# A change to a kernel

A Trainium2 kernel in raw Bass. Each change is traced through the code before it is run; then its result is given, and at the end why.

## The inputs

From the reference program:

~~~python
kernel_name = 'mk_sandwich_d2_jaxref_r8_cc9c5e'
~~~

The reference program's inputs, by name, type and shape:

~~~text
L0_attn_x: float32 [4, 1024, 128]
L0_attn_qkv_w: float32 [128, 384]
L0_attn_qkv_b: float32 [384]
L0_attn_out_w: float32 [128, 128]
L0_attn_out_b: float32 [128]
L0_attn_g_attn: float32 [128]
L0_attn_b_attn: float32 [128]
L0_attn_g1: float32 [128]
L0_attn_b1: float32 [128]
L0_attn_g2: float32 [128]
L0_attn_b2: float32 [128]
L0_attn_w_ctx: float32 [128, 128]
L0_attn_w_x: float32 [128, 128]
L0_attn_b_inl: float32 [128]
L0_attn_ff_w1: float32 [128, 512]
L0_attn_ff_b1: float32 [512]
L0_attn_ff_w2: float32 [512, 128]
L0_attn_ff_b2: float32 [128]
L0_ffn_Wg: float32 [128, 8]
L0_ffn_bg: float32 [8]
L0_ffn_W1: float32 [8, 128, 512]
L0_ffn_b1: float32 [8, 512]
L0_ffn_W2: float32 [8, 512, 128]
L0_ffn_b2: float32 [8, 128]
L1_attn_norm_w: float32 [128]
L1_attn_norm_b: float32 [128]
L1_attn_in_proj_w: float32 [128, 512]
L1_attn_conv_w: float32 [256, 4]
L1_attn_conv_b: float32 [256]
L1_attn_x_proj_w: float32 [256, 96]
L1_attn_dt_proj_w: float32 [64, 256]
L1_attn_dt_proj_b: float32 [256]
L1_attn_A_log: float32 [256, 16]
L1_attn_D_param: float32 [256]
L1_attn_out_proj_w: float32 [256, 128]
L1_ffn_g_info: float32 [12, 2, 128]
L1_ffn_W_qkv: float32 [128, 384]
L1_ffn_W_proj: float32 [128, 128]
L1_ffn_b_proj: float32 [128]
~~~

## The kernel

This version passes the check below. Parts that the changes do not touch are left out, as marked.

~~~python
from contextlib import ExitStack
import concourse.bass as bass
from concourse import mybir
F32 = mybir.dt.float32
BF16 = mybir.dt.bfloat16
ALU = mybir.AluOpType
ACT = mybir.ActivationFunctionType
AX = mybir.AxisListType
P = 128
B, S, D = 4, 1024, 128
CH = 512
H, HD = 16, 8
SCALE = float(HD) ** -0.5
GH = 4
GROUPS = B * H // GH
SLOTS_Q = (0, 0, 0, 1, 1, 2)
SLOTS_K = (0, 1, 2, 0, 1, 0)
NS = len(SLOTS_Q)
HROWS = 64
R_MASK = NS * HD
R_MAX = R_MASK + 2
R_END = R_MAX + 3
NEG = -1.0e30
QT = S // P
REG = 5
XQ = 32
FF = 512
E = 8
DI, DS, DR, KC = 256, 16, 64, 4
CI = DI // P
STEPS = 8
EPS = 1e-5
COLS = {}
for _name, _n in (("q_b", 1), ("k_b", 1), ("out_b", 1), ("g_attn", 1), ("b_attn", 1), ("g1", 1), ("b1", 1),
                  ("g2", 1), ("b2", 1), ("b_inl", 1), ("ff_b1", FF // P), ("ff_b2", 1), ("moe_b1", E * FF // P),
                  ("moe_b2", E), ("norm_w", 1), ("norm_b", 1), ("conv_w", CI * KC), ("conv_b", CI), ("dt_b", CI),
                  ("A_log", CI * DS), ("D_param", CI), ("q_gate", 1), ("proj_b", 1), ("part12", 1), ("part2", 1)):
    COLS[_name] = (sum(n for _, n in COLS.values()), _n)
NCOLS = sum(n for _, n in COLS.values())
def build(nc, a, out):
    scratch_q = nc.dram_tensor("scratch_q", [B * H, HROWS, S], BF16).ap()
    scratch_k = nc.dram_tensor("scratch_k", [B * H, HROWS, S], BF16).ap()
    scratch_o = nc.dram_tensor("scratch_o", [B, H // GH, P, S], F32).ap()
    scratch_x = nc.dram_tensor("scratch_x", [B, H // GH, P, XQ], F32).ap()
    with ExitStack() as ctx:
        def sb(name, shape, dt=F32):
            return ctx.enter_context(nc.sbuf_tensor(name, shape, dt))
        phase_sems = []
        def sem(name):
            phase_sems.append(nc.alloc_semaphore(name))
            return phase_sems[-1]
        def end_phase():
            nc.clear_and_free_semaphores(phase_sems)
            phase_sems.clear()
            nc.all_engine_barrier()
        x_res = sb("x_res", [P, B * S])
        h0 = sb("h0", [P, B * S])
        v_tok = sb("v_tok", [P, B * QT * D])
        w = {}
        for name, shape, dt in (
                ("cols", [P, NCOLS], F32), ("qkv_w", [P, 3 * D], F32), ("v_bias", [P, CH], F32),
                ("out_w", [P, H // GH, D], F32), ("w_ctx", [P, D], F32), ("w_x", [P, D], F32),
                ("ff_w1", [P, FF], F32), ("ff_w2", [P, FF // P, D], F32), ("Wg", [P, E], F32), ("bg", [P, CH // P * E], F32),
                ("W1", [P, E, FF], F32), ("W2", [P, E, FF // P, D], F32), ("in_proj_w", [P, 2 * DI], F32),
                ("x_proj_dt", [P, CI, DR], F32), ("x_proj_bc", [P, CI, 3 * 2 * DS], F32), ("dt_proj_w", [DR, DI], F32),
                ("out_proj_w", [P, CI, D], F32), ("qkv2_w", [P, 3 * D], F32), ("proj_w", [P, H // GH, D], F32),
                ("ident", [P, P], F32), ("mean_w", [P, P], F32), ("den_sel", [P, P], F32),
                ("head_sel", [P, H], F32), ("head_back", [H, P], F32), ("sim_sum", [H, P], F32), ("iota", [P, CH // P, E], F32),
                ("ident_b", [P, P], BF16), ("mask_qk", [P, P], BF16), ("mask_kq", [P, P], BF16),
                ("exp_sel", [E, E, P], BF16), ("bc_sel", [6 * DS, 2 * DS, P], BF16)):
            w[name] = sb("w_" + name, shape, dt)
        def col(name, i=0):
            at = COLS[name][0] + i
            return w["cols"][:, at:at + 1]
        eps_col = sb("eps_col", [P, 1])
        a_neg = sb("a_neg", [P, CI * DS])
        q_gate_sel = sb("q_gate_sel", [P, H])
        gate_tmp = sb("gate_tmp", [P, 4])
        bc_parts = sb("bc_parts", [6 * DS, S], BF16)
        m_cat = sb("m_cat", [P, 2, 40])
        m_col = sb("m_col", [P, P])
        m_neg = sb("m_neg", [40, 2, P])
        m_parts = sb("m_parts", [40, 2, 3, P], BF16)
        qx = sb("qx", [P, 2, 2, XQ], BF16)
        small = sb("small", [P, 2, 160])
        onehot_b = sb("onehot_b", [E, 2, CH], BF16)
        NWK = 21
        work = sb("work", [P, NWK, S])
        ps = ctx.enter_context(nc.psum_tensor("ps", [P, 8, CH], F32))
        def chunks(slot):
            return [work[:, slot, c * CH:(c + 1) * CH] for c in range(2)]
        def bank(c, i):
            return ps[:, 4 * c + i, :]
        XR, DEV, SQ, RSTD, NRM = (chunks(i) for i in range(5))
        CTX, XA, XS, CW, GV, TT_ = (chunks(i) for i in range(5, 11))
        OL = [work[:, 11 + 2 * c:13 + 2 * c, :].rearrange("p a n -> p (a n)").rearrange("p (g n) -> p g n", g=4)
              for c in range(2)]
        HID = [work[:, 15 + 2 * c:17 + 2 * c, :].rearrange("p a n -> p (a n)").rearrange("p (m n) -> p m n", m=4)
               for c in range(2)]
        XIN = [work[:, 12, c * CH:(c + 1) * CH].rearrange("p (t f) -> p t f", t=4) for c in range(2)]
        QK32 = [work[:, 5 + c, :].rearrange("p (a n) -> p a n", a=2) for c in range(2)]
        REST = [work[:, 7 + c, :].rearrange("p (a n) -> p a n", a=2) for c in range(2)]
        PARTS = [work[:, 9:12, :].rearrange("p a n -> p (a n)")[:, 1536 * c:1536 * (c + 1)].bitcast(BF16)
                 .rearrange("p (t a n) -> p t a n", t=3, a=2) for c in range(2)]
        MOE_Y, ACC = chunks(5), chunks(6)
        XN = chunks(13)
        CONV = work[:, 17:20, :].rearrange("p a n -> p (a n)")[:, 0:CI * (KC - 1 + S)].rearrange("p (i n) -> p i n", i=CI)
        def norm_sems(tag):
            return {k: sem(f"{tag}_{k}") for k in ("mean", "centred", "squared", "var", "log", "rstd", "out", "affine")}
        def norm_pe(pe, s, n, src, ready):
            for c in range(2):
                ready(pe, c)
                nc.tensor.matmul(bank(c, 0), w["mean_w"][:, :], src[c], start=True, stop=True).then_inc(s["mean"], 1)
            for c in range(2):
                pe.wait_ge(s["squared"], n + c)
                nc.tensor.matmul(bank(c, 0), w["mean_w"][:, :], SQ[c], start=True, stop=True).then_inc(s["var"], 1)
        def norm_act(act, s, n):
            for c in range(2):
                act.wait_ge(s["centred"], n + c)
                nc.scalar.activation(SQ[c], DEV[c], ACT.Square).then_inc(s["squared"], 1)
            for c in range(2):
                act.wait_ge(s["var"], n + c)
                nc.scalar.activation(RSTD[c], bank(c, 0), ACT.Ln, bias=eps_col[:, :]).then_inc(s["log"], 1)
                act.wait_ge(s["log"], n + c)
                nc.scalar.activation(RSTD[c], RSTD[c], ACT.Exp, scale=-0.5).then_inc(s["rstd"], 1)
        def norm_dve(dve, s, n, src, dst, gain=None, shift=None, n_affine=None):
            for c in range(2):
                dve.wait_ge(s["mean"], n + c)
                nc.vector.tensor_tensor(DEV[c], src[c], bank(c, 0), ALU.subtract).then_inc(s["centred"], 1)
            for c in range(2):
                dve.wait_ge(s["rstd"], n + c)
                nc.vector.tensor_tensor(dst[c], DEV[c], RSTD[c], ALU.mult).then_inc(s["out"], 1)
                if gain:
                    dve.wait_ge(s["out"], n + c)
                    nc.vector.tensor_scalar(dst[c], dst[c], col(gain), col(shift), ALU.mult,
                                            ALU.add).then_inc(s["affine"], 1)
        def qkv_sems(tag):
            d = {k: sem(f"{tag}_{k}") for k in ("qk", "v", "qk_sb", "part1", "rest", "part2", "part3", "v_kept")}
            d["stored"] = [sem(f"{tag}_stored{c}") for c in range(2)]
            return d
        def qkv_pe(pe, s, n, weights, src, ready):
            for c in range(2):
                ready(pe, c)
                for i in range(2):
                    mm = nc.tensor.matmul(bank(c, 1 + i), weights[:, i * D:(i + 1) * D], src[c], start=True, stop=True)
                mm.then_inc(s["qk"], 1)
                for t in range(CH // P):
                    mm = nc.tensor.matmul(ps[:, 4 * c + 3, t * P:(t + 1) * P], src[c][:, t * P:(t + 1) * P],
                                          weights[:, 2 * D:3 * D], start=True, stop=True)
                mm.then_inc(s["v"], 1)
        def qkv_act(act, s, n, biased):
            for c in range(2):
                act.wait_ge(s["qk"], n + c)
                for i, name in enumerate(("q_b", "k_b")):
                    bias = col(name) if biased else 0.0
                    nc.scalar.activation(QK32[c][:, i, :], bank(c, 1 + i), ACT.Identity,
                                         bias=bias).then_inc(s["qk_sb"], 1)
                act.wait_ge(s["qk_sb"], 2 * (n + c))
                nc.scalar.copy(PARTS[c][:, 0, :, :], QK32[c]).then_inc(s["part1"], 1)
            for c in range(2):
                act.wait_ge(s["rest"], n + c)
                nc.scalar.copy(PARTS[c][:, 1, :, :], REST[c]).then_inc(s["part2"], 1)
        def qkv_dve(dve, s, n, b, biased):
            for c in range(2):
                dve.wait_ge(s["v"], n + c)
                dst = v_tok[:, bass.ds(b * S + c * CH, CH)]
                if biased:
                    ins = nc.vector.tensor_tensor(dst, bank(c, 3), w["v_bias"][:, :], ALU.add)
                else:
                    ins = nc.vector.tensor_scalar(dst, bank(c, 3), 1.0, None, ALU.mult)
                ins.then_inc(s["v_kept"], 1)
                dve.wait_ge(s["part1"], n + c)
                nc.vector.tensor_tensor(REST[c], QK32[c], PARTS[c][:, 0, :, :], ALU.subtract).then_inc(s["rest"], 1)
            for c in range(2):
                dve.wait_ge(s["part2"], n + c)
                nc.vector.tensor_tensor(PARTS[c][:, 2, :, :], REST[c], PARTS[c][:, 1, :, :],
                                        ALU.subtract).then_inc(s["part3"], 1)
        def qkv_store(sp, s, n, b):
            for c in range(2):
                sp.wait_ge(s["part3"], n + c)
                for i, (dram, slots) in enumerate(((scratch_q, SLOTS_Q), (scratch_k, SLOTS_K))):
                    for k, part in enumerate(slots):
                        sp.dma_start(dram[bass.ds(b * H, H), k * HD:(k + 1) * HD, c * CH:(c + 1) * CH],
                                     PARTS[c][:, part, i, :]).then_inc(s["stored"][c], 16)
        STORED = 2 * NS * 16
        QP = [work[:, i, :].bitcast(BF16).rearrange("p (r n) -> p r n", r=2) for i in range(2)]
        KP = [work[:, 2 + i, :].bitcast(BF16).rearrange("p (r n) -> p r n", r=2) for i in range(2)]
        VP = [work[:, 4 + i, :].rearrange("p (k j d) -> p k j d", k=QT, j=GH) for i in range(2)]
        EB = [work[:, 6 + i, :].rearrange("p (a n) -> p a n", a=2) for i in range(4)]
        OS, RD, ONT = chunks(10), chunks(11), chunks(12)
        SX = work[:, 13, 0:3 * XQ].rearrange("p (a n) -> p a n", a=3)
        SA = [ps[:, i, :] for i in range(2)]
        SB = [ps[:, 2 + 2 * i:4 + 2 * i, :] for i in range(2)]
        OB = [ps[:, 6 + i, :] for i in range(2)]
        def attention(tag, causal):
            NX = 0 if causal else 1
            s1 = []
            for j in range(GH):
                for qt in range(QT):
                    for half in range(2):
                        width = min(CH, P * (qt + 1) - CH * half) if causal else CH
                        if width > 0:
                            s1.append((j, qt, half, width, causal and width == P * (qt + 1) - CH * half))
            s1 += [("x", None, half, CH, False) for half in range(2)] * NX
            NU = len(s1)
            assert NU % 2 == 0
            s2 = []
            for qh in range(2):
                for kc in range(QT):
                    for pr in range(2):
                        off = max(0, P * kc - CH * qh) if causal else 0
                        if off < CH:
                            s2.append((qh, kc, pr, off, causal and P * kc >= CH * qh))
            last = [max(i for i, u in enumerate(s2) if u[0] == qh) for qh in range(2)]
            lastk = [max(u[1] for u in s2 if u[0] == qh) for qh in range(2)]
            s2 += [("x", None, None, 0, False)] * NX
            NV = len(s2)
            NO = 2 + NX
            DELAY = 5
            sems = {k: sem(f"{tag}_{k}") for k in (
                "scores1", "scores1_read", "max", "m_ready", "m_turned", "m_chain", "m_split",
                "v_ready", "scores2", "exp_done", "pv_done", "o_sb", "den", "inv", "normed", "o_free")}
            loaded = [sem(f"{tag}_loaded{p}") for p in range(2)]
            m_rows = [sem(f"{tag}_m_rows{p}") for p in range(2)]
            o_stored = [sem(f"{tag}_o_stored{q}") for q in range(NO)]
            LOAD = 16 * (2 * GH + 2 * GH * NX)
            MROWS = 16 * (3 * GH + 3 * GH * NX)
            def heads(j):
                return 64 * (j % 2), j // 2
            def sp_load(sp, gi, p):
                for j in range(GH):
                    r, pr = heads(j)
                    sp.dma_start(QP[p][r:r + R_MAX, pr, :], scratch_q[gi * GH + j, 0:R_MAX, :]).then_inc(loaded[p], 16)
                    sp.dma_start(KP[p][r:r + R_END, pr, :], scratch_k[gi * GH + j, 0:R_END, :]).then_inc(loaded[p], 16)
                    if NX:
                        sp.dma_start(qx[r:r + R_MASK, p, pr, :],
                                     scratch_q[gi * GH + j, 0:R_MASK, 0:XQ]).then_inc(loaded[p], 16)
                        sp.dma_start(qx[r + R_MASK:r + R_MAX, p, pr, :], a["x_rows"]).then_inc(loaded[p], 16)
            def sp_rows(sp, gi, p):
                sp.wait_ge(sems["m_split"], gi + 1)
                for j in range(GH):
                    r, pr = heads(j)
                    for t in range(3):
                        sp.dma_start(QP[p][r + R_MAX + t:r + R_MAX + t + 1, pr, :],
                                     m_parts[QT * j:QT * j + QT, p, t, :]).then_inc(m_rows[p], 16)
                        if NX:
                            sp.dma_start(qx[r + R_MAX + t:r + R_MAX + t + 1, p, pr, :],
                                         m_parts[32:33, p, t, XQ * j:XQ * j + XQ]).then_inc(m_rows[p], 16)
            def sp_store(sp, gi):
                for q in range(2):
                    sp.wait_ge(sems["normed"], gi * NO + q + 1)
                    dst = scratch_o.rearrange("b g p n -> (b g) p n")[gi, :, q * CH:(q + 1) * CH]
                    sp.dma_start(dst, ONT[q]).then_inc(o_stored[q], 16)
                if NX:
                    sp.wait_ge(sems["normed"], gi * NO + 3)
                    sp.dma_start(scratch_x.rearrange("b g p n -> (b g) p n")[gi, :, :], SX[:, 2, :]).then_inc(o_stored[2], 16)
            def pe_max(pe, gi, p, k, u):
                base = gi * (NU + 1)
                if u == 0:
                    pe.wait_ge(loaded[p], k * LOAD)
                pe.wait_ge(sems["scores1_read"], base + 1 + max(0, u - 1))
                if u == NU:
                    pe.wait_ge(sems["m_ready"], gi + 1)
                    nc.tensor.transpose(SA[0][:, 0:P], m_col[:, :], w["ident"][:, :]).then_inc(sems["m_turned"], 1)
                    return
                j, qt, half, width, diag = s1[u]
                dst = SA[u % 2]
                if j == "x":
                    pe.wait_ge(loaded[p], LOAD)
                    for j in range(GH):
                        r, pr = heads(j)
                        mm = nc.tensor.matmul(dst[32 * j:32 * j + XQ, :], qx[r:r + R_MAX, p, pr, :],
                                              KP[p][r:r + R_MAX, pr, half * CH:(half + 1) * CH], start=True, stop=True)
                    mm.then_inc(sems["scores1"], 1)
                    return
                r, pr = heads(j)
                mm = nc.tensor.matmul(dst[:, 0:width], QP[p][r:r + R_MAX, pr, qt * P:(qt + 1) * P],
                                      KP[p][r:r + R_MAX, pr, half * CH:half * CH + width], start=True, stop=not diag)
                if diag:
                    mm = nc.tensor.matmul(dst[:, width - P:width], w["ident_b"][:, :], w["mask_qk"][:, :],
                                          start=False, stop=True)
                mm.then_inc(sems["scores1"], 1)
            def pe_scores(pe, gi, p, k, v):
                base = gi * NV
                if v == 0:
                    pe.wait_ge(m_rows[p], k * MROWS)
                pe.wait_ge(sems["exp_done"], base + 1 + max(0, v - 1))
                qh, kc, pr, off, diag = s2[v]
                dst = SB[v % 2]
                if qh == "x":
                    for kc in range(QT):
                        for j in range(GH):
                            r, pr = heads(j)
                            mm = nc.tensor.matmul(dst[:, j % 2, XQ * (2 * kc + pr):XQ * (2 * kc + pr + 1)], KP[p][r:r + R_END, pr, kc * P:(kc + 1) * P],
                                                  qx[r:r + R_END, p, pr, :], start=True, stop=True)
                    mm.then_inc(sems["scores2"], 1)
                    return
                for i in range(2):
                    r = 64 * i
                    mm = nc.tensor.matmul(dst[:, i, off:CH], KP[p][r:r + R_END, pr, kc * P:(kc + 1) * P],
                                          QP[p][r:r + R_END, pr, qh * CH + off:(qh + 1) * CH], start=True, stop=not diag)
                    if diag:
                        mm = nc.tensor.matmul(dst[:, i, off:off + P], w["ident_b"][:, :], w["mask_kq"][:, :],
                                              start=False, stop=True)
                mm.then_inc(sems["scores2"], 1)
            def pe_values(pe, gi, p, v):
                if v == 0:
                    pe.wait_ge(sems["v_ready"], gi + 1)
                pe.wait_ge(sems["exp_done"], gi * NV + v + 2)
                qh, kc, pr, off, _ = s2[v]
                if qh == "x":
                    pe.wait_ge(sems["o_free"], o_need(gi, 2))
                    for kc in range(QT):
                        for j in range(GH):
                            at = XQ * (2 * kc + j // 2)
                            mm = nc.tensor.matmul(OB[0][32 * j:32 * j + 32, 0:XQ], VP[p][:, kc, j, :],
                                                  EB[v % 4][:, j % 2, at:at + XQ],
                                                  start=(kc == 0), stop=(kc == QT - 1))
                    mm.then_inc(sems["pv_done"], 1)
                    return
                if kc == 0 and pr == 0:
                    pe.wait_ge(sems["o_free"], o_need(gi, qh))
                for i in range(2):
                    j = 2 * pr + i
                    mm = nc.tensor.matmul(OB[qh][32 * j:32 * j + 32, off:CH], VP[p][:, kc, j, :], EB[v % 4][:, i, off:CH],
                                          start=(kc == 0), stop=(kc == lastk[qh]))
                mm.then_inc(sems["pv_done"], 1)
            def pe_den(pe, gi, o):
                pe.wait_ge(sems["o_sb"], gi * NO + o + 1)
                dst, src = (OB[0][:, 0:XQ], SX[:, 0, :]) if o == 2 else (OB[o], OS[o])
                nc.tensor.matmul(dst, w["den_sel"][:, :], src, start=True, stop=True).then_inc(sems["den"], 1)
            def o_need(gi, o):
                return gi * NO + ((NO if NX else 1), 2, NO + 1)[o]
            def due(v):
                return max(0, -(-NU * (v - DELAY + 1) // (NV - DELAY)))
            def pe_step(pe, gi, p, k, ahead):
                u = 0
                pe_scores(pe, gi, p, k, 0)
                pe_scores(pe, gi, p, k, 1)
                for v in range(NV):
                    while ahead and u < due(v):
                        pe_max(pe, gi + 1, 1 - p, k + p, u)
                        u += 1
                    pe_values(pe, gi, p, v)
                    if v + 2 < NV:
                        pe_scores(pe, gi, p, k, v + 2)
                    if v == last[0] + 3:
                        pe_den(pe, gi, 0)
                    if NX and v == last[1]:
                        pe_den(pe, gi, 1)
                if ahead:
                    pe_max(pe, gi + 1, 1 - p, k + p, NU)
                pe_den(pe, gi, NO - 1)
            def act_step(act, gi, p):
                for v in range(NV):
                    qh, kc, pr, off, _ = s2[v]
                    act.wait_ge(sems["scores2"], gi * NV + v + 1)
                    act.wait_ge(sems["pv_done"], gi * NV + 1 + max(0, v - 3))
                    nc.scalar.activation(EB[v % 4][:, :, off:CH], SB[v % 2][:, :, off:CH], ACT.Exp,
                                         scale=SCALE).then_inc(sems["exp_done"], 1)
                    if v == last[0] + 2:
                        act_copy(act, gi, 0)
                    if NX and v == last[1]:
                        act_copy(act, gi, 1)
                act_copy(act, gi, NO - 1)
            def act_copy(act, gi, o):
                act.wait_ge(sems["pv_done"], gi * NV + (NV if o == 2 else last[o] + 1) + 1)
                dst, src = (SX[:, 0, :], OB[0][:, 0:XQ]) if o == 2 else (OS[o], OB[o])
                act.wait_ge(sems["o_free"], gi * NO + o + 1)
                nc.scalar.copy(dst, src).then_inc(sems["o_sb"], 1)
            def dve_max(dve, gi, u):
                dve.wait_ge(sems["scores1"], gi * NU + u + 1)
                j, qt, half, width, _ = s1[u]
                at = 32 if j == "x" else QT * j + qt
                nc.vector.tensor_reduce(m_cat[:, half, at:at + 1], SA[u % 2][:, 0:width], AX.X,
                                        ALU.max).then_inc(sems["scores1_read"], 1)
            def dve_rows(dve, gi, p):
                n = 33 if NX else 32
                dve.wait_ge(sems["scores1_read"], gi * (NU + 1) + NU + 1)
                nc.vector.tensor_tensor(m_col[:, 0:n], m_cat[:, 0, 0:n], m_cat[:, 1, 0:n],
                                        ALU.max).then_inc(sems["m_ready"], 1)
                dve.wait_ge(sems["m_turned"], gi + 1)
                nc.vector.tensor_scalar(m_neg[:, 0, :], SA[0][0:40, 0:P], -1.0, None,
                                        ALU.mult).then_inc(sems["scores1_read"], 1)
                k = gi * 3
                dve.wait_ge(sems["scores1_read"], (gi + 1) * (NU + 1) + 1)
                nc.vector.tensor_copy(m_parts[:, p, 0, :], m_neg[:, 0, :]).then_inc(sems["m_chain"], 1)
                dve.wait_ge(sems["m_chain"], k + 1)
                nc.vector.tensor_tensor(m_neg[:, 1, :], m_neg[:, 0, :], m_parts[:, p, 0, :],
                                        ALU.subtract).then_inc(sems["m_chain"], 1)
                dve.wait_ge(sems["m_chain"], k + 2)
                nc.vector.tensor_copy(m_parts[:, p, 1, :], m_neg[:, 1, :]).then_inc(sems["m_chain"], 1)
                dve.wait_ge(sems["m_chain"], k + 3)
                nc.vector.tensor_tensor(m_parts[:, p, 2, :], m_neg[:, 1, :], m_parts[:, p, 1, :],
                                        ALU.subtract).then_inc(sems["m_split"], 1)
            def dve_out(dve, gi, o):
                dve.wait_ge(sems["den"], gi * NO + o + 1)
                den, inv, src, dst = ((OB[0][:, 0:XQ], SX[:, 1, :], SX[:, 0, :], SX[:, 2, :]) if o == 2
                                      else (OB[o], RD[o], OS[o], ONT[o]))
                nc.vector.reciprocal(inv, den).then_inc(sems["inv"], 1)
                dve.wait_ge(sems["inv"], gi * NO + o + 1)
                if o < 2:
                    dve.wait_ge(o_stored[o], gi * 16 + 16)
                else:
                    dve.wait_ge(o_stored[2], gi * 16 + 16)
                nc.vector.tensor_tensor(dst, src, inv, ALU.mult).then_inc(sems["normed"], 1)
                dve.wait_ge(sems["normed"], gi * NO + o + 1)
                dve.sem_inc(sems["o_free"], 1)
            def dve_step(dve, gi, p, ahead):
                u = 0
                for v in range(NV):
                    while ahead and u < due(v):
                        dve_max(dve, gi + 1, u)
                        u += 1
                    if v == last[0] + 5:
                        dve_out(dve, gi, 0)
                if NX:
                    dve_out(dve, gi, 1)
                if ahead:
                    dve_rows(dve, gi + 1, 1 - p)
                dve_out(dve, gi, 2 if NX else 1)
            return dict(locals())
        def run_attention(tag, causal):
            t = attention(tag, causal)
            sems, NO, NX, NV = t["sems"], t["NO"], t["NX"], t["NV"]
            steps = GROUPS // 2 - 1
            with nc.Block() as block:
                @block.sync
                def _(sp):
                    for q in range(NO):
                        sp.sem_inc(t["o_stored"][q], 16)
                    t["sp_load"](sp, 0, 0)
                    t["sp_load"](sp, 1, 1)
                    t["sp_rows"](sp, 0, 0)
                    with sp.Fori(0, steps) as i:
                        for s in range(2):
                            g = i * 2 + s
                            t["sp_rows"](sp, g + 1, 1 - s)
                            t["sp_store"](sp, g)
                            sp.wait_ge(sems["pv_done"], g * NV + NV + 1)
                            t["sp_load"](sp, g + 2, s)
                    t["sp_rows"](sp, GROUPS - 1, 1)
                    t["sp_store"](sp, GROUPS - 2)
                    t["sp_store"](sp, GROUPS - 1)
                    for q in range(NO):
                        sp.wait_ge(t["o_stored"][q], 16 * (GROUPS + 1))
                @block.tensor
                def _(pe):
                    pe.sem_inc(sems["pv_done"], 1)
                    for u in range(t["NU"] + 1):
                        t["pe_max"](pe, 0, 0, 1, u)
                    with pe.Fori(0, steps) as i:
                        for s in range(2):
                            t["pe_step"](pe, i * 2 + s, s, i + 1, True)
                    t["pe_step"](pe, GROUPS - 2, 0, GROUPS // 2, True)
                    t["pe_step"](pe, GROUPS - 1, 1, GROUPS // 2, False)
                @block.scalar
                def _(act):
                    act.preload_act_table_set("natural_log_exp_and_others")
                    act.sem_inc(sems["exp_done"], 1)
                    with act.Fori(0, steps) as i:
                        for s in range(2):
                            t["act_step"](act, i * 2 + s, s)
                    for g in range(GROUPS - 2, GROUPS):
                        t["act_step"](act, g, g % 2)
                @block.vector
                def _(dve):
                    dve.sem_inc(sems["scores1_read"], 1)
                    dve.sem_inc(sems["o_free"], NO)
                    for u in range(t["NU"]):
                        t["dve_max"](dve, 0, u)
                    t["dve_rows"](dve, 0, 0)
                    with dve.Fori(0, steps) as i:
                        for s in range(2):
                            t["dve_step"](dve, i * 2 + s, s, True)
                    t["dve_step"](dve, GROUPS - 2, 0, True)
                    t["dve_step"](dve, GROUPS - 1, 1, False)
                v_init = sem(f"{tag}_v_init")
                def pool_v(pool, b, g, p):
                    rows = v_tok[:, bass.ds(b * S, S)].rearrange("p (k f) -> p k f", k=QT)
                    for j in range(GH):
                        at = (g * GH + j) * HD
                        ins = nc.gpsimd.tensor_copy(VP[p][:, :, j, 0:HD], rows[:, :, at:at + HD])
                    ins.then_inc(sems["v_ready"], 1)
# ... lines 485 to 504 left out
        with nc.Block() as block:
            @block.sync
            def _(sp):
                for name, t in w.items():
                    dst = t[tuple(slice(None) for _ in t.shape)]
                    sp.dma_start(dst, a[name]).then_inc(s_w, 16)
                sp.wait_ge(s_zero, 2)
                for b in range(B):
                    hs = slice(b * H, (b + 1) * H)
                    for dram in (scratch_q, scratch_k):
                        sp.dma_start(dram[hs, R_MASK:R_MAX, :], zero_tile[0:2 * H, :]).then_inc(s_rows0, 16)
                    sp.dma_start(scratch_k[hs, R_MAX:R_END, :], one_tile[0:3 * H, :]).then_inc(s_rows0, 16)
                sp.wait_ge(s_rows0, 16 * 3 * B)
            @block.gpsimd
            def _(pool):
                pool.memset(zero_tile, 0.0).then_inc(s_zero, 1)
                pool.memset(one_tile, 1.0).then_inc(s_zero, 1)
                pool.memset(eps_col[:, :], EPS).then_inc(s_zero, 1)
                pool.memset(m_cat[:, :, :], -3.0e38)
                pool.memset(m_col[:, :], 0.0)
            @block.scalar
            def _(act):
                act.preload_act_table_set("natural_log_exp_and_others")
                act.wait_ge(s_w, 16 * len(w))
                act.wait_ge(s_gate[7], 1)
                nc.scalar.activation(a_neg[:, :], a_neg[:, :],
                                     ACT.Exp).then_inc(s_gate[0], 1)
                nc.scalar.activation(gate_tmp[:, 0:1], col("q_gate"), ACT.Square).then_inc(s_gate[1], 1)
                act.wait_ge(s_gate[2], 1)
                nc.scalar.activation(gate_tmp[0:H, 1:2], ps[0:H, 0, 0:1], ACT.Ln).then_inc(s_gate[3], 1)
                act.wait_ge(s_gate[3], 1)
                nc.scalar.activation(gate_tmp[0:H, 2:3], gate_tmp[0:H, 1:2], ACT.Exp, scale=-0.5).then_inc(s_gate[4], 1)
            @block.tensor
            def _(pe):
                pe.wait_ge(s_w, 16 * len(w))
                pe.wait_ge(s_gate[1], 1)
                nc.tensor.matmul(ps[0:H, 0, 0:1], w["head_sel"][:, :], gate_tmp[:, 0:1], start=True,
                                 stop=True).then_inc(s_gate[2], 1)
                pe.wait_ge(s_gate[4], 1)
                nc.tensor.matmul(ps[:, 1, 0:1], w["head_back"][:, :], gate_tmp[0:H, 2:3], start=True,
                                 stop=True).then_inc(s_gate[5], 1)
            @block.vector
            def _(dve):
                dve.wait_ge(s_w, 16 * len(w))
                nc.vector.tensor_scalar(a_neg[:, :], w["cols"][:, COLS["A_log"][0]:COLS["A_log"][0] + CI * DS], 80.0,
                                        None, ALU.min).then_inc(s_gate[7], 1)
                dve.wait_ge(s_gate[0], 1)
                nc.vector.tensor_scalar(a_neg[:, :], a_neg[:, :], -1.0, None, ALU.mult)
                dve.wait_ge(s_gate[5], 1)
                nc.vector.tensor_tensor(gate_tmp[:, 3:4], col("q_gate"), ps[:, 1, 0:1], ALU.mult).then_inc(s_gate[6], 1)
                dve.wait_ge(s_gate[6], 1)
                nc.vector.tensor_scalar(q_gate_sel[:, :], w["head_sel"][:, :], gate_tmp[:, 3:4], None, ALU.mult)
        end_phase()
        a_norm, a_qkv = norm_sems("a_norm"), qkv_sems("a_qkv")
# ... lines 559 to 563 left out
            def _(sp):
                with sp.Fori(0, B) as b:
                    for c in range(2):
                        sp.wait_ge(a_free, b * 2 + c + 1)
                        sp.dma_start(XIN[c], x_dram[bass.ds(b * QT + 4 * c, 4), :, :].rearrange("t p f -> p t f")
                                     ).then_inc(a_x[c], 16)
                    qkv_store(sp, a_qkv, b * 2 + 1, b)
                for c in range(2):
                    sp.wait_ge(a_qkv["stored"][c], STORED * B)
# ... lines 573 to 587 left out
            def _(act):
                act.preload_act_table_set("natural_log_exp_and_others")
                with act.Fori(0, B) as b:
                    norm_act(act, a_norm, b * 4 + 1)
                    norm_act(act, a_norm, b * 4 + 3)
                    qkv_act(act, a_qkv, b * 2 + 1, True)
                    for c in range(2):
                        act.wait_ge(a_qkv["stored"][c], b * STORED + STORED)
            @block.vector
            def _(dve):
                with dve.Fori(0, B) as b:
                    for c in range(2):
                        dve.wait_ge(a_turned, b * 2 + c + 1)
                        nc.vector.tensor_copy(XR[c], bank(c, 0)).then_inc(a_copied, 1)
                    norm_dve(dve, a_norm, b * 4 + 1, XR, NRM)
                    norm_dve(dve, a_norm, b * 4 + 3, NRM, XN, "g_attn", "b_attn", n_affine=b * 2 + 1)
                    qkv_dve(dve, a_qkv, b * 2 + 1, b, True)
                    dve.wait_ge(a_kept, b * 4 + 4)
            @block.gpsimd
            def _(pool):
                with pool.Fori(0, B) as b:
                    for c in range(2):
                        pool.wait_ge(a_copied, b * 2 + c + 1)
                        nc.gpsimd.tensor_copy(x_res[:, bass.ds(b * S + c * CH, CH)], XR[c]).then_inc(a_kept, 1)
                    for c in range(2):
                        pool.wait_ge(a_norm["out"], b * 4 + c + 1)
                        nc.gpsimd.tensor_copy(h0[:, bass.ds(b * S + c * CH, CH)], NRM[c]).then_inc(a_kept, 1)
# ... lines 615 to 617 left out
        CV = [[work[:, 13 + c, i * CH:(i + 1) * CH] for i in range(CI)] for c in range(2)]
        SZ, U, DL, DU, DA, DBU, HS, HC = ([work[:, k + i, :] for i in range(CI)] for k in (5, 7, 9, 11, 13, 15, 17, 19))
        SP1 = [[work[:, 15 + c, i * CH:(i + 1) * CH] for i in range(CI)] for c in range(2)]
        SP2 = chunks(20)
        YT = DBU
        B_HI = [SQ[c].bitcast(BF16)[0:6 * DS, 0:CH] for c in range(2)]
        B_MID = [SQ[c].bitcast(BF16)[0:6 * DS, CH:2 * CH] for c in range(2)]
        B_REST = [DEV[c][0:6 * DS, :] for c in range(2)]
        DT = [RSTD[c][0:DR, :] for c in range(2)]
        SIM16 = [work[0:H, 14, c * CH:(c + 1) * CH] for c in range(2)]
        def gate(c, k):
            return small[:, c, 32 * k:32 * k + 32].rearrange("p (t e) -> p t e", t=4)
# ... lines 630 to 632 left out
        NLN = 9
# ... lines 634 to 643 left out
        def cols_of(b, c):
            return bass.ds(b * S + c * CH, CH)
        with nc.Block() as block:
            @block.sync
            def _(sp):
                with sp.Fori(0, B) as b:
                    sp.wait_ge(cs["trip_end"], b + 1)
                    for c in range(2):
                        src = scratch_o.rearrange("b g p n -> b p g n")[b, :, :, c * CH:(c + 1) * CH]
                        sp.dma_start(OL[c], src).then_inc(c_ol[c], 16)
                    qkv_store(sp, qs, b * 2 + 1, b)
                for c in range(2):
                    sp.wait_ge(qs["stored"][c], STORED * B)
            @block.tensor
            def _(pe):
                with pe.Fori(0, B) as b:
                    n = b * 2 + 1
                    def lnv(i):
                        return b * (2 * NLN) + 2 * i + 1
                    def ready(s, value):
                        return lambda e, c: e.wait_ge(s, value + c)
# ... lines 665 to 682 left out
                    M = FF // P
# ... lines 684 to 760 left out
                    def row(k, bank0, s):
                        for c in range(2):
                            mm = nc.tensor.matmul(ps[:, bank0 + c, :], w["bc_sel"][:, k, :],
                                                  bc_parts[:, c * CH:(c + 1) * CH], start=True, stop=True)
                        mm.then_inc(s, 1)
                    def add_state(k, i):
                        pe.wait_ge(cs["hc"], b * (DS * CI) + 2 * k + i + 1)
                        for c in range(2):
                            mm = nc.tensor.matmul(ps[:, 4 + 2 * i + c, :], w["ident"][:, :], HC[i][:, c * CH:(c + 1) * CH],
                                                  start=(k == 0), stop=(k == DS - 1))
                        mm.then_inc(cs["y_sum"], 1)
# ... lines 772 to 803 left out
            def _(act):
                with act.Fori(0, B) as b:
                    n = b * 2 + 1
                    def lnv(i):
                        return b * (2 * NLN) + 2 * i + 1
# ... lines 809 to 819 left out
                    M = FF // P
# ... lines 821 to 882 left out
                    norm_act(act, ln, lnv(8))
                    qkv_act(act, qs, n, False)
                    for c in range(2):
                        nc.scalar.activation(SQ[c], QK32[c][:, 0, :], ACT.Square).then_inc(cs["q_sq"], 1)
# ... lines 887 to 892 left out
            def _(dve):
                dve.sem_inc(cs["trip_end"], 1)
                with dve.Fori(0, B) as b:
                    n = b * 2 + 1
                    def lnv(i):
                        return b * (2 * NLN) + 2 * i + 1
                    for c in range(2):
                        dve.wait_ge(cs["att"], n + c)
                        nc.vector.tensor_scalar(CTX[c], bank(c, 1), col("out_b"), None, ALU.add).then_inc(cs["ctx"], 1)
                        dve.wait_ge(cs["ctx"], n + c)
                        nc.vector.tensor_tensor(XA[c], CTX[c], h0[:, cols_of(b, c)], ALU.add).then_inc(cs["xa"], 1)
# ... lines 904 to 938 left out
                    for c in range(2):
# ... lines 940 to 942 left out
                        dve.wait_ge(cs["g_sb"], n + c)
                        nc.vector.tensor_reduce(gmax[c], gate(c, 0), AX.X, ALU.max).then_inc(cs["g_max"], 1)
                        dve.wait_ge(cs["g_max"], n + c)
                        for t in range(4):
                            ins = nc.vector.tensor_scalar(gate(c, 1)[:, t, :], gate(c, 0)[:, t, :], gmax[c][:, t:t + 1], None,
                                                          ALU.is_lt)
                        ins.then_inc(cs["g_less"], 1)
# ... lines 950 to 955 left out
                        for t in range(4):
                            ins = nc.vector.tensor_scalar(gate(c, 3)[:, t, :], iota[:, t, :], gmin[c][:, t:t + 1], None,
                                                          ALU.is_equal)
                        ins.then_inc(cs["onehot"], 1)
# ... lines 960 to 1051 left out
                    norm_dve(dve, ln, lnv(8), XR, XN)
                    qkv_dve(dve, qs, n, b, False)
                    for c in range(2):
                        dve.wait_ge(cs["sim_inv"], n + c)
                        nc.vector.tensor_tensor(SIM16[c], bank(c, 1)[0:H, :], RSTD[c][0:H, :], ALU.mult).then_inc(cs["sim_prod"], 1)
                    for c in range(2):
                        dve.wait_ge(cs["sim"], n + c)
                        nc.vector.tensor_scalar(h0[:, cols_of(b, c)], bank(c, 2), 1.0, None, ALU.mult).then_inc(cs["sim_kept"], 1)
                    dve.wait_ge(cs["kept"], n + 1)
                    for c in range(2):
# ... lines 1062 to 1064 left out
            def _(pool):
                with pool.Fori(0, B) as b:
                    for c in range(2):
                        pool.wait_ge(cs["xr3"], b * 2 + c + 1)
                        nc.gpsimd.tensor_copy(x_res[:, cols_of(b, c)], XR[c]).then_inc(cs["kept"], 1)
# ... lines 1070 to 1073 left out
        with nc.Block() as block:
            @block.vector
            def _(dve):
                count = [0]
                def link(ins):
                    count[0] += 1
                    ins.then_inc(d_chain, 1)
                    dve.wait_ge(d_chain, count[0])
                sims = h0[:, :].rearrange("p (b n) -> p b n", b=B)
                link(nc.vector.tensor_reduce(lim[:, 0:1], sims[:, :, REG:S], AX.XY, ALU.min))
                link(nc.vector.tensor_reduce(lim[:, 1:2], sims[:, :, REG:S], AX.XY, ALU.max))
                link(nc.vector.tensor_tensor(lim[:, 2:3], lim[:, 1:2], lim[:, 0:1], ALU.subtract))
                link(nc.vector.reciprocal(lim[:, 3:4], lim[:, 2:3]))
                link(nc.vector.tensor_scalar(h0[:, :], h0[:, :], lim[:, 0:1], lim[:, 3:4], ALU.subtract, ALU.mult))
                link(nc.vector.tensor_scalar(h0[:, :], h0[:, :], 0.9, None, ALU.is_gt))
                for k, (mul, add, reg) in enumerate(((1.0, 0.0, 1.0), (-1.0, 1.0, 0.0), (-NEG, NEG, 0.0), (NEG, 0.0, 0.0))):
                    link(nc.vector.tensor_scalar(rows_bf[k][0:H, :], h0[0:H, :], mul, add, ALU.mult, ALU.add))
# ... lines 1091 to 1093 left out
            def _(sp):
                sp.wait_ge(d_rows, 4)
                for k, (dram, row) in enumerate(((scratch_q, R_MASK), (scratch_q, R_MASK + 1), (scratch_k, R_MASK),
                                                 (scratch_k, R_MASK + 1))):
                    for b in range(B):
                        sp.dma_start(dram[b * H:(b + 1) * H, row, :], rows_bf[k][0:H, b * S:(b + 1) * S]).then_inc(d_stored, 16)
                sp.wait_ge(d_stored, 16 * 4 * B)
        end_phase()
        run_attention("e", False)
        end_phase()
        fs = {k: sem("f_" + k) for k in ("reg_sum", "reg", "proj", "ao", "xr", "turned", "y_sb", "trip_end")}
# ... lines 1105 to 1108 left out
        OX = work[:, 19, 0:4 * XQ].rearrange("p (g n) -> p g n", g=4)
        YO = [work[:, 20, c * CH:(c + 1) * CH] for c in range(2)]
        out_rows = out.rearrange("b (t p) f -> (b t) p f", p=P)
        with nc.Block() as block:
# ... lines 1113 to 1146 left out
            def _(act):
                act.preload_act_table_set("natural_log_exp_and_others")
                with act.Fori(0, B) as b:
                    norm_act(act, f_norm, b * 2 + 1)
                    for c in range(2):
                        act.wait_ge(fs["turned"], b * 2 + c + 1)
                        nc.scalar.copy(YO[c], bank(c, 2)).then_inc(fs["y_sb"], 1)
            @block.vector
            def _(dve):
                dve.sem_inc(fs["trip_end"], 1)
                with dve.Fori(0, B) as b:
# ... lines 1158 to 1161 left out
                    dve.wait_ge(fs["reg_sum"], b + 1)
                    nc.vector.tensor_scalar(OL[0][:, :, 0:REG], OX[:, :, 0:REG], 0.5, None, ALU.mult).then_inc(fs["reg"], 1)
                    for c in range(2):
                        dve.wait_ge(fs["proj"], n + c)
                        nc.vector.tensor_scalar(XA[c], bank(c, 1), col("proj_b"), None, ALU.add).then_inc(fs["ao"], 1)
                    norm_dve(dve, f_norm, n, XA, NRM)
                    for c in range(2):
# ... lines 1169 to 1173 left out
def kernel(**inputs):
# ... lines 1175 to 1179 left out
    def vec(v):
        return v.reshape(-1, P).T
    def padded_heads(weight):
        m = np.zeros((H // GH, GH, 32, weight.shape[1]), f32)
        m[:, :, 0:HD] = weight.reshape(H // GH, GH, HD, -1)
        return np.ascontiguousarray(m.reshape(H // GH, P, -1).transpose(1, 0, 2))
# ... lines 1186 to 1203 left out
    q = np.arange(P)
    head = (q[:, None] // HD == np.arange(H)[None, :]).astype(f32)
    den = np.zeros((P, P), f32)
    den[q // 32 * 32 + HD, q] = 1.0
    bc = x["L1_attn_x_proj_w"][:, DR:].reshape(CI, P, 2 * DS).transpose(1, 0, 2)
    arrays = {
        "x": x["L0_attn_x"].reshape(B * QT, P, D),
        "cols": np.concatenate([columns[name] for name in COLS], axis=1),
        "qkv_w": x["L0_attn_qkv_w"], "v_bias": np.tile(x["L0_attn_qkv_b"][2 * D:], (P, CH // D)),
        "out_w": padded_heads(x["L0_attn_out_w"]), "w_ctx": x["L0_attn_w_ctx"], "w_x": x["L0_attn_w_x"],
        "ff_w1": x["L0_attn_ff_w1"], "ff_w2": x["L0_attn_ff_w2"].reshape(FF // P, P, D).transpose(1, 0, 2),
        "Wg": x["L0_ffn_Wg"], "bg": np.tile(x["L0_ffn_bg"], (P, CH // P)), "W1": x["L0_ffn_W1"].transpose(1, 0, 2),
# ... lines 1216 to 1221 left out
        "sim_sum": np.full((H, P), 1.0 / H, f32), "iota": np.broadcast_to(np.arange(E, dtype=f32), (P, CH // P, E)),
        "ident_b": eye.astype(bf16), "mask_qk": np.where(q[None, :] > q[:, None], NEG, 0.0).astype(bf16),
        "mask_kq": np.where(q[:, None] > q[None, :], NEG, 0.0).astype(bf16),
        "exp_sel": np.repeat(np.eye(E, dtype=f32)[:, :, None], P, axis=2).astype(bf16),
        "bc_sel": np.repeat((rows[:, None] % (2 * DS) == np.arange(2 * DS)[None, :])[:, :, None], P, axis=2).astype(bf16),
        "x_rows": np.repeat(np.array([[0.0], [1.0]], f32), XQ, axis=1).astype(bf16),
    }
    arrays = {k: np.ascontiguousarray(v) for k, v in arrays.items()}
    nc = _bacc.Bacc("TRN2", target_bir_lowering=False, num_devices=1)
    handles = {k: nc.dram_tensor(f"in_{k}", v.shape, mybir.dt.from_np(v.dtype), kind="ExternalInput").ap()
               for k, v in arrays.items()}
    out = nc.dram_tensor("out_0", (B, S, D), F32, kind="ExternalOutput").ap()
# ... lines 1234 to 1237 left out
~~~

## The check

Each version is built for the chip and then run in the instruction-level simulator with its race detector on. The run must end, and the outputs must be finite and agree with the reference within bounds. A version can fail by a data race, a semaphore race, a deadlock, NaN or inf, wrong values, a read of memory that it has not written, or a refusal by the build. The simulator fills memory that was never written with NaN and refuses most reads of bytes that still belong to an earlier tile.

## Change 1, to the kernel above

~~~diff
--- before.py
+++ after.py
@@ -201,7 +201,8 @@
                         width = min(CH, P * (qt + 1) - CH * half) if causal else CH
                         if width > 0:
                             s1.append((j, qt, half, width, causal and width == P * (qt + 1) - CH * half))
-            s1 += [("x", None, half, CH, False) for half in range(2)] * NX
+            for half in range(2 * NX):
+                s1.insert(len(s1) - 1 - 2 * half, ("x", None, half, CH, False))
             NU = len(s1)
             assert NU % 2 == 0
             s2 = []
@@ -258,7 +259,9 @@
                 base = gi * (NU + 1)
                 if u == 0:
                     pe.wait_ge(loaded[p], k * LOAD)
-                pe.wait_ge(sems["scores1_read"], base + 1 + max(0, u - 1))
+                if u == NU or s1[u][0] != "x":
+                    early = u + 1 < NU and s1[u + 1][0] == "x"
+                    pe.wait_ge(sems["scores1_read"], base + 1 + max(0, u - 1 + early))
                 if u == NU:
                     pe.wait_ge(sems["m_ready"], gi + 1)
                     nc.tensor.transpose(SA[0][:, 0:P], m_col[:, :], w["ident"][:, :]).then_inc(sems["m_turned"], 1)
@@ -266,7 +269,6 @@
                 j, qt, half, width, diag = s1[u]
                 dst = SA[u % 2]
                 if j == "x":
-                    pe.wait_ge(loaded[p], LOAD)
                     for j in range(GH):
                         r, pr = heads(j)
                         mm = nc.tensor.matmul(dst[32 * j:32 * j + XQ, :], qx[r:r + R_MAX, p, pr, :],
~~~

### Trace

1. The diff, hunk by hunk.
 - Hunk 1 replaces the appended `"x"` units by `s1.insert(len(s1) - 1 - 2 * half, ...)`. It touches the order of `s1`, so the bank `SA[u % 2]` and the `m_cat` column of each late unit.
 - Hunk 2 skips the `scores1_read` wait for `"x"` units and raises the wait of the unit before one by `early`.
 - Hunk 3 drops `pe.wait_ge(loaded[p], LOAD)` from the `"x"` branch, which reads `qx` and `KP`.

2. The new order. With `causal` false, the loops give 4·8·2 = 64 units, old 0 to old 63. For half 0 the insert is at 63: old 62, x0, old 63. For half 1 the length is 65 and the index is 65-1-2 = 62. The tail is 61: old 61, 62: x1, 63: old 62, 64: x0, 65: old 63. NU = 66, so `assert NU % 2 == 0` holds, and no two x units are adjacent. With `causal` true, `range(0)` inserts nothing and `early` is always False, so that attention keeps its waits.

3. Can x1 at u=62 overwrite bank 0 before DVE has read unit 60? `scores1_read` starts at 1 and DVE adds one per unit in order, so `base + 1 + n` means units 0 to n-1 are read. At u=61, `s1[62][0] == "x"`, so the wait is base+1+61: units 0 to 60 are read. Unit 62 follows on the same PE queue, so the wait at u=61 holds it too.

4. Same question for x0 at u=64, bank 0, last used by unit 62. At u=63 `early` is True and the wait is base+1+63, which covers units 0 to 62. Bank 1 at u=63 was used by unit 61, also covered. At u=65, `u + 1 < NU` is false, so the wait is base+1+64, covering units 0 to 63 and hence bank 1. A middle trip, u=30, waits for base+1+29, covering unit 28.

5. The transpose at u=NU=66 writes `SA[0]`. `u == NU` short-circuits before `s1[66]` is indexed, and `early` is False without indexing `s1[67]`. The wait is base+1+65, which includes the read of unit 64; `m_ready` then waits for the merged maxima. For the next group u=0 waits for its own base+1, equal to the old base + 67 + 1: 66 unit reads plus the `m_neg` read. Both banks are free there.

6. Do the stricter waits deadlock? The unit before an x now needs the read of unit u-1, which PE has already issued. In `pe_step`, NV = 33 and `due(v)` = ceil(66(v-4)/28): due(30)=62, due(31)=64, due(32)=66. Unit 61 goes at v=30, units 62 and 63 at v=31, units 64 and 65 at v=32. DVE stops for `dve_out(dve, gi, 0)` at v=20, after due(20)=38 units; PE has issued `pe_den(pe, gi, 0)` at v=18. The second `dve_out` follows DVE's whole loop, so DVE can serve units 60 and 62 without any later PE work. In the prologue DVE runs straight through `dve_max`. No cycle appears.

7. The dropped `loaded` wait. At u=0 the same PE call sequence waits for `k * LOAD` with k at least 1. LOAD = 16·(8+8) = 256, matching the sixteen DMAs of `sp_load`, `qx` rows and `x_rows` included. The removed threshold, one LOAD, is never larger. The next refill waits for `pv_done` of this group, issued after these matmuls. Data is present and protected.

8. Does DVE pair the right data? `dve_max` reads the same `s1`, waits for `gi * NU + u + 1`, and the x unit increments `scores1` once, on its last matmul. The Trainium skill's TensorE page states that matmuls complete in program order, so all four 32-row strips are there. x1 fills `m_cat[:, 1, 32]`, x0 `m_cat[:, 0, 32]`; `half` travels in the tuple, so reversed order leaves the maximum unchanged. `dve_rows` waits for all 66 reads.

9. Bank conflicts: x1 writes bank 0 while DVE may read unit 61 in bank 1; x0 writes bank 0 while unit 63 is read in bank 1. The PSUM page of the Trainium skill makes different banks safe.

10. Weighing: kernel and run_attention are partly left out, but the printed lines decide. No fault stands. The riskiest access is the unguarded x matmul into bank 0 at u=62 and u=64, closed by `max(0, u - 1 + early)` on the preceding unit. The forecast is a pass.

Verdict before the run: it passes the check (chance of passing: 95 in 100).

### Result

The version passed the check.

## Why change 1 passed

A near version failed with a data race:

~~~text
PsumBankConflict: PSUM bank conflict (core 0): DVE READ(ps) and the earlier PE WRITE(ps) both use PSUM bank 0, partitions 0-31, and nothing orders them: the earlier instruction is PE instruction #5190 and engine DVE is only synchronized with PE instructions through #5185.
Prior Instruction I-7252 :  PE Matmult out=[dt.float32@ps_set:[[4096, 32], [1, 512]]] in=[dt.bfloat16@work_set+4096:[[43008, 50], [1, 512]], dt.bfloat16@qx_set:[[128, 50], [1, 32]]] start_tensor_calc=True stop_tensor_calc=True tile_size=(64, 32) tile_position=(0, 0) 
[cut]
~~~

From that version to this one:

~~~diff
--- before.py
+++ after.py
@@ -203,5 +203,5 @@
                             s1.append((j, qt, half, width, causal and width == P * (qt + 1) - CH * half))
             for half in range(2 * NX):
-                s1.insert(len(s1) - 1 - half, ("x", None, half, CH, False))
+                s1.insert(len(s1) - 1 - 2 * half, ("x", None, half, CH, False))
             NU = len(s1)
             assert NU % 2 == 0
~~~

The place where it could most easily have broken is an `"x"` matmul entering its bank with no `scores1_read` wait of its own. One raised wait, on the unit before it, must stand in, and that works only if an ordinary unit precedes each `"x"` unit. The index `len(s1) - 1 - 2 * half` ensures it: x1 is unit 62, x0 is unit 64. Unit 61 waits for `base + 1 + 61`, so unit 60 has been read; unit 63 waits for `base + 1 + 63`, so unit 62 has been read. Bank 0 is free both times.

With `len(s1) - 1 - half` both inserts fall at index 63, giving x1 at 63 and x0 at 64. Unit 62's wait covers units 0 to 61, which frees bank 1 for x1. Unit 63 then skips its wait, and so does x0, which may write bank 0 before unit 62 is read.

The message fits: PE #5190 is a `qx` matmul into bank 0, partitions 0-31. If #5185 is unit 62's matmul, four matmuls of x1 follow and #5190 is x0's first. That the DVE read is unit 62's is likely, since the message does not name it.

The ordering rule comes from the code; that two engines must not share a bank and quadrant comes from the Trainium skill's PSUM page.

On a chip. No chip run of this version is shown, and a pass in the simulator leaves that open.

The trace in hindsight. The forecast was right. Step 2 (no adjacent `"x"` units) with steps 3 and 4 decided it. Step 1 is false in "the `m_cat` column of each late unit": `at` is 32 or `QT * j + qt`, taken from the tuple, so moving a unit leaves its column alone; step 8 uses this correctly. Recounted and correct: 66 units, NV 33, `due` of 38, 62, 64 and 66 at v = 20, 30, 31 and 32, and LOAD 256. The pass agrees with step 6 on deadlock and step 7 on the dropped `loaded` wait. No step rested on left-out lines.

To carry over. Where a unit's buffer wait is moved onto its predecessor, list the final order by hand and check that each unit without a wait follows one whose raised wait covers the last reader of that same PSUM bank.
